# A change to a kernel

A Trainium2 kernel in raw Bass. Each change is traced through the code before it is run; then its result is given, and at the end why.

## The inputs

From the reference program:

~~~python
kernel_name = 'mk_sandwich_d2_jaxref_r8_98d689'
~~~

The reference program's inputs, by name, type and shape:

~~~text
L0_attn_batch: float32 [16, 512, 128]
L0_attn_W_qkv: float32 [128, 384]
L0_attn_u_qkv: float32 [384]
L0_attn_sigma_qkv: float32 [1]
L0_attn_W_proj: float32 [128, 128]
L0_attn_u_proj: float32 [128]
L0_attn_sigma_proj: float32 [1]
L0_ffn_W_gate: float32 [128, 8]
L0_ffn_W1: float32 [8, 128, 512]
L0_ffn_b1: float32 [8, 512]
L0_ffn_W2: float32 [8, 512, 128]
L0_ffn_b2: float32 [8, 128]
L1_attn_Wq: float32 [128, 128]
L1_attn_bq: float32 [128]
L1_attn_Wk: float32 [128, 128]
L1_attn_bk: float32 [128]
L1_attn_Wv: float32 [128, 128]
L1_attn_bv: float32 [128]
L1_attn_Wo: float32 [128, 128]
L1_attn_bo: float32 [128]
L1_attn_pos_emb: float32 [1, 8, 125]
L1_ffn_Win: float32 [128, 64]
L1_ffn_bin_: float32 [64]
L1_ffn_W1: float32 [64, 16]
L1_ffn_b1: float32 [64, 16]
L1_ffn_W2: float32 [64, 16]
L1_ffn_b2: float32 [64]
L1_ffn_Wout: float32 [64, 128]
L1_ffn_bout: float32 [128]
~~~

## The kernel

This version passes the check below. Parts that the changes do not touch are left out, as marked.

~~~python
import concourse.bass as bass
from concourse import mybir
from contextlib import ExitStack
F32 = mybir.dt.float32
BF16 = mybir.dt.bfloat16
ALU = mybir.AluOpType
ACT = mybir.ActivationFunctionType
AX = mybir.AxisListType
P = 128
S, N, D = 16, 512, 128
C = N // P
T = S * C
# ... lines 13 to 15 left out
E, HID = 8, 512
F = HID // P
# ... lines 18 to 26 left out
    def __init__(self, sem, base=0):
        self.sem, self.base, self.n = sem, base, 0
    def __call__(self, instruction, by=1):
# ... lines 30 to 33 left out
def await_(eng, passed, sem, value):
    eng.wait_ge(sem, value)
    eng.sem_inc(passed, 1)
def load_and_prepare(nc, a, t, sem):
# ... lines 38 to 44 left out
    with ExitStack() as ctx:
        def sb(name, shape, dt=F32):
            return ctx.enter_context(nc.sbuf_tensor(name, shape, dt))
        def ps(name):
            return ctx.enter_context(nc.psum_tensor(name, [P, 512], F32))
# ... lines 50 to 60 left out
        half = sb("half", [P, 2])
# ... lines 62 to 87 left out
        with nc.Block() as block:
# ... lines 89 to 155 left out
            def _(dve):
# ... lines 157 to 199 left out
                done(dve.tensor_copy(t.w_kink[:, :], pa[:, :]))
# ... lines 201 to 210 left out
                dve.wait_ge(s_pe, 7)
                dve.tensor_tensor(t.b_out[:, :], pd[:, 224:225], bout_col[:, :], ALU.add).then_inc(s_vec, 1)
R = S // C
# ... lines 214 to 224 stand in the diff
    m.s_columns, m.s_biased = sem("weight_columns_summed"), sem("weights_with_bias")
    m.s_b1, m.s_means = sem("expert_biases_loaded"), sem("mean_weights_set")
    m.s_vec = sem("vector_step_experts")
# ... lines 228 to 233 left out
    m.s_h, m.s_relu, m.s_y = sem("hidden_ready"), sem("relu_done"), sem("expert_product")
    m.s_total, m.s_y1, m.s_x1 = sem("experts_summed"), sem("experts_normalised"), sem("experts_added")
    m.passed = {k: sem("passed2_" + k) for k in ("vector", "scalar", "pool", "sync")}
    passed = m.passed
    m.xn1, m.xn1_t, m.xn1_t2 = sb("xn1", [P, G, D]), sb("xn1_t", [P, N]), sb("xn1_t2", [P, N])
    m.xe, m.hidden, m.total = sb("xe", [P, XE, N]), sb("hidden", [P, 4, N]), sb("total", [P, G, D])
    m.mask_all, m.mask_t = sb("mask_all", [P, E, N]), sb("mask_t", [E, N])
    stats_p, mv_p, rstd_p, shift_p = sb("stats_p", [P, G, 6]), sb("mv_p", [P, G, 2]), sb("rstd_p", [P, G]), sb("shift_p", [P, G])
    stats_e, mv_e, rstd_e, shift_e = sb("stats_e", [P, G, 6]), sb("mv_e", [P, G, 2]), sb("rstd_e", [P, G]), sb("shift_e", [P, G])
# ... lines 243 to 258 stand in the diff
        pool.memset(minus_mean, -1.0 / D).then_inc(m.s_means, 1)
        pool.memset(plus_mean, 1.0 / D).then_inc(m.s_means, 1)
    def pe_columns(pe, e, bank):
# ... lines 262 to 289 left out
    def p_row_root(pool, j):
        if j > 0:
            await_(pool, passed["pool"], m.s_xnp, j)
        p_root(pool, mv_p, rstd_p, shift_p, m.s_var_p, m.s_shift_p, m.s_rstd_p, j)
    def p_sum_root(pool, j):
        if j > 0:
            await_(pool, passed["pool"], m.s_y1, j)
        p_root(pool, mv_e, rstd_e, shift_e, m.s_var_e, m.s_shift_e, m.s_rstd_e, j)
# ... lines 298 to 302 left out
    def pe_turn_rows(pe, j, bank, s_fill):
        pe.wait_ge(m.s_xnp, j + 1)
        for n in range(G):
            mm = pe.transpose(bank[:, n * P:(n + 1) * P], m.xn1[:, n, :], t.ident[:, :])
        mm.then_inc(s_fill, 1)
    def pe_gates(pe, bank, s_fill):
        for n in range(G):
            mm = pe.matmul(bank[:, n * E:(n + 1) * E], m.xn1_t2[:, n * P:(n + 1) * P], t.w_gate[:, :], start=True, stop=True)
        mm.then_inc(s_fill, 1)
# ... lines 312 to 337 left out
    def pe_mask(pe, j, bank, s_fill):
        pe.wait_ge(m.s_mask, j + 1)
        for n in range(G):
            mm = pe.transpose(bank[0:E, n * P:(n + 1) * P], gexp[:, n, :], t.ident[:, :])
        mm.then_inc(s_fill, 1)
# ... lines 343 to 362 left out
    def a_expert_rows(act, j):
        if j > 0:
            await_(act, passed["scalar"], m.s_xe, E * j)
        act.activation(m.xn1_t[:, :], m.xn1_t2[:, :], ACT.Copy, bias=1.0).then_inc(m.s_xt, 1)
    def p_weighted_rows(pool, x):
        j, e = x // E, x % E
        if e == 0:
            await_(pool, passed["pool"], m.s_mask_lo, 16 * j + 16)
            await_(pool, passed["pool"], m.s_xt, j + 1)
        if e == E // 2:
            await_(pool, passed["pool"], m.s_mask_hi, 16 * j + 16)
        if x >= XE:
            await_(pool, passed["pool"], m.s_h, F * (x - XE + 1))
        pool.tensor_tensor(m.xe[:, x % XE, :], m.xn1_t[:, :], m.mask_all[:, e, :], ALU.mult).then_inc(m.s_xe, 1)
# ... lines 377 to 390 left out
    def pe_expert(pe, q, bank):
        j, k = q // (E * F), q % (E * F)
# ... lines 393 to 399 left out
        for n in range(G):
            mm = pe.matmul(bank[:, n * P:(n + 1) * P], m.hidden[:, q % 4, n * P:(n + 1) * P], t.w2[:, k, :],
                           start=False, stop=(k == E * F - 1), skip_group_check=True)
        mm.then_inc(m.s_y, 1)
    def a_total(act, j, bank):
        if j > 0:
            await_(act, passed["scalar"], m.s_x1, j)
        await_(act, passed["scalar"], m.s_y, E * F * (j + 1))
        act.activation(m.total[:, :, :], bank[:, :].rearrange("p (g d) -> p g d", g=G), ACT.Copy).then_inc(m.s_total, 1)
# ... lines 409 to 428 left out
    m.v_row_stats, m.p_row_root, m.a_rows, m.pe_turn_rows = v_row_stats, p_row_root, a_rows, pe_turn_rows
    m.pe_gates, m.v_gates, m.a_gate_exp, m.v_mask, m.pe_mask, m.a_mask = pe_gates, v_gates, a_gate_exp, v_mask, pe_mask, a_mask
    m.d_mask_low, m.d_mask_high, m.a_expert_rows, m.p_weighted_rows = d_mask_low, d_mask_high, a_expert_rows, p_weighted_rows
    m.pe_hidden, m.a_relu, m.pe_expert = pe_hidden, a_relu, pe_expert
    m.a_total, m.v_sum_stats, m.p_sum_root, m.a_sum_scale, m.v_sum_add = a_total, v_sum_stats, p_sum_root, a_sum_scale, v_sum_add
    return m
NQ = 4
PAIRS = H // 2
QUADS = PAIRS // 2
STEPS = 2 * NQ
AHEAD = 14
# ... lines 440 to 448 stand in the diff
def causal_attention(nc, a, t, m, sem):
    scratch = {k: nc.dram_tensor("stack_" + k, [H, PARTS, HD, N], BF16, kind="Internal").ap() for k in "qk"}
    part_of = {"q": [0, 0, 0, 1, 1, 2], "k": [0, 1, 2, 0, 1, 0]}
    x_t = t.x[:, :, :].rearrange("p (c s) d -> p c s d", s=S)
# ... lines 453 to 467 left out
    passed = {k: sem("passed_" + k) for k in ("tensor", "vector", "scalar", "pool", "sync")}
# ... lines 469 to 471 left out
    def fills_of(b):
# ... lines 473 to 475 left out
        if b not in GATES_IN_ROW:
# ... lines 477 to 483 left out
    for b in range(S):
        first_fill.append(first_fill[b] + len(fills_of(b)))
    def fill_no(b, name):
        return before_fills.index(name) if b < 0 else first_fill[b] + fills_of(b).index(name)
    with ExitStack() as ctx:
        def sb(name, shape, dt=F32):
            return ctx.enter_context(nc.sbuf_tensor(name, shape, dt))
        s_bank = ctx.enter_context(nc.psum_tensor("scores", [P, 2, 512], F32))
        st_bank = ctx.enter_context(nc.psum_tensor("turned", [P, 2, 512], F32))
        o_bank = ctx.enter_context(nc.psum_tensor("o_bank", [P, 512], F32))
        misc = ctx.enter_context(nc.psum_tensor("misc", [P, 512], F32))
        h_bank = ctx.enter_context(nc.psum_tensor("hidden_bank", [P, 512], F32))
        y_bank = ctx.enter_context(nc.psum_tensor("experts_bank", [P, 512], F32))
# ... lines 497 to 500 left out
        outs, attn = sb("outs", [P, N]), sb("attn", [P, NQ, D])
        attn_t, rden = sb("attn_t", [P, N]), sb("rden", [P, NQ, 4])
        rest, xn = attn_t, attn_t[:, :].rearrange("p (c d) -> p c d", d=D)
        xn_t, y = sb("xn_t", [P, N]), m.xn1
# ... lines 505 to 508 left out
        def ahead(b, w, s, by):
# ... lines 510 to 513 left out
        def pe_scores(pe, b, par, w, s):
# ... lines 515 to 523 left out
            for e in range(2):
                mm = pe.matmul(s_bank[:, e, width - P:width], t.ident16[:, :], t.causal16[:, :],
                               start=False, stop=True, skip_group_check=True)
            mm.then_inc(s_scores, 1)
# ... lines 528 to 531 left out
        def pe_scores_turned(pe, b, par, w, s):
# ... lines 533 to 536 left out
            for e in range(2):
                pe.wait_ge(s_exp, 64 * b + 16 * w + 2 * s + e + 1)
                pe.matmul(st_bank[:, e, 0:N - kt * P], t.k_stack[64 * e:64 * e + KS + MR, par, u, kt * P:(kt + 1) * P],
                          t.q_stack[64 * e:64 * e + KS + MR, par, u, kt * P:N], start=True, stop=True).then_inc(s_st, 1)
        def pe_values(pe, b, par, w, kt):
# ... lines 542 to 546 left out
            for g in range(4):
                mm = pe.matmul(o_bank[32 * g:32 * g + 32, kt * P:N], t.v_ext[:, par, kt, 4 * w + g, :],
                               probs[:, g, KEYS_AT[kt]:KEYS_AT[kt] + N - kt * P], start=(kt == 0), stop=(kt == NQ - 1),
                               skip_group_check=True)
            mm.then_inc(s_av, 1)
        def pe_turn_outputs(pe, b, w, fill):
            pe.wait_ge(s_o_copied, 4 * b + w + 2)
            pe_fill_wait(pe, fill)
            for qt in range(NQ):
                mm = pe.transpose(misc[:, qt * P:(qt + 1) * P], outs[:, qt * P:(qt + 1) * P], t.ident[:, :])
            mm.then_inc(s_misc, 1)
        def pe_project_in(pe, b, piece, fill):
            pe_fill_wait(pe, fill)
            if piece == 0:
                pe.wait_ge(s_xn, b + 1)
                for c in range(NQ):
                    mm = pe.transpose(misc[:, c * P:(c + 1) * P], xn[:, c, :], t.ident[:, :])
            else:
                mm = pe.matmul(misc[:, :], t.w_qkv[:, (piece - 1) * D:piece * D], xn_t[:, :], start=True, stop=True)
            mm.then_inc(s_misc, 1)
        def pe_project_values(pe, next_fill):
            pe_fill_wait(pe, next_fill)
            for c in range(NQ):
                mm = pe.matmul(misc[:, c * P:(c + 1) * P], xn_t[:, c * P:(c + 1) * P], t.w_qkv[:, 2 * D:3 * D],
                               start=True, stop=True)
            mm.then_inc(s_v, 1)
        def pe_project_out(pe, piece, fill):
            pe_fill_wait(pe, fill)
            for c in range(NQ):
                tile = misc[:, c * P:(c + 1) * P]
                if piece == 0:
                    mm = pe.transpose(tile, attn[:, c, :], t.ident[:, :])
                else:
                    mm = pe.matmul(tile, attn_t[:, c * P:(c + 1) * P], t.w_proj[:, :], start=True, stop=True)
            mm.then_inc(s_misc, 1)
        def pe_row(pe, b, par, first=False, late=False, last=False):
            late, gates = late or last, GATES_IN_ROW.get(b)
            for w in range(QUADS):
                for s in range(STEPS):
                    pe_scores_turned(pe, b, par, w, s)
                    bb, ww, ss = ahead(b, w, s, AHEAD)
                    if not (last and STEPS * w + s + AHEAD >= STEPS * QUADS):
                        pe_scores(pe, bb, par if STEPS * w + s + AHEAD < STEPS * QUADS else 1 - par, ww, ss)
# ... lines 590 to 593 left out
                    if s == 1 and w == 0 and not first:
                        pe_values(pe, b - 1, 1 - par, QUADS - 1, 3)
# ... lines 596 to 603 left out
                    if s == 6 and w > 0:
                        pe_turn_outputs(pe, b, w - 1, fill_no(b, f"turn{w - 1}"))
                    if s == 6 and w == 0 and not first:
                        pe_turn_outputs(pe, b - 1, 3, fill_no(b, "turn3"))
                    if w == 1 and s in (1, 3) and not first:
# ... lines 609 to 619 left out
                    if gates is not None and w == 1 and s == 7:
                        pe_fill_wait(pe, fill_no(b, "mask"))
                        m.pe_mask(pe, gates, misc, s_misc)
# ... lines 623 to 631 stand in the diff
            if s == 0 and not (isinstance(b, int) and 4 * b + w < 2):
                dve.wait_ge(s_mparts, 4 * b + w - 1)
            dve.wait_ge(s_scores, 32 * b + 8 * w + s + 1)
# ... lines 635 to 651 left out
        def v_norm_in(dve, b):
# ... lines 653 to 655 left out
            for c in range(NQ):
                ins = dve.tensor_scalar(xn[:, c, :], x_t[:, c, b, :], mv[:, c, 0:1], rstd[:, c:c + 1],
# ... lines 658 to 671 left out
        def v_out_add(dve, own, b):
# ... lines 673 to 678 left out
            dve.tensor_tensor(x_t[:, :, b, :], x_t[:, :, b, :], y[:, :, :], ALU.add).then_inc(s_row_done, 1)
        def v_row(dve, b, own, first=False, late=False, last=False):
            late, gates = late or last, GATES_IN_ROW.get(b)
            for w in range(QUADS):
                for s in range(STEPS):
                    if not (last and STEPS * w + s + AHEAD >= STEPS * QUADS):
                        v_maxima(dve, *ahead(b, w, s, AHEAD))
                    if s == 7 and (w > 0 or not first):
                        v_norm_outputs(dve, own, (w - 1) % QUADS, fill_no(b, f"turn{(w - 1) % QUADS}"))
# ... lines 688 to 709 left out
                    item = item_at(b, w, s)
# ... lines 711 to 746 left out
        def turned_before(b, w, first):
            if w >= 2:
                return fill_no(b, f"turn{w - 2}")
            if w == 1:
                return None if first else fill_no(b, "turn3")
            return fill_no(b - 1, "turn2")
        def a_row(act, b, par, first=False, late=False, last=False):
            late, gates = late or last, GATES_IN_ROW.get(b)
            for w in range(QUADS):
                for s in range(STEPS):
# ... lines 757 to 759 left out
                    if s == 2 and w > 0:
                        a_copy_outputs(act, b, w - 1, turned_before(b, w, first))
                    if s == 2 and w == 0 and not first:
                        a_copy_outputs(act, b - 1, 3, turned_before(b, w, first))
# ... lines 764 to 767 left out
                    if w == 1 and s == 1 and not first:
                        a_copy_misc(act, attn_t[:, :], fill_no(b, "out0"))
                    if w == 1 and s == 3 and not first:
# ... lines 771 to 775 left out
                    if gates is not None and w == 0 and s == 7:
                        a_copy_misc(act, m.xn1_t2[:, :], fill_no(b, "rows_turned"))
# ... lines 778 to 781 left out
                    if gates == 0 and w == 2 and s == 0:
                        m.a_expert_rows(act, 0)
                    item = item_at(b, w, s)
                    if item is not None and item >= E * F and item % (E * F) == 0:
# ... lines 786 to 794 stand in the diff
                        if k % 4 == 2:
                            u = k // 4
                            act.dma_start(t.w1[:, u, :], a["L0_ffn_W1"][u]).then_inc(t.experts_loaded, 16)
                            act.dma_start(t.w2[:, F * u:F * u + F, :], a["L0_ffn_W2"][u].rearrange("(f p) d -> p f d", p=P))\
# ... lines 799 to 818 left out
        def p_rstd(pool, m, r, which, b):
            await_(pool, passed["pool"], s_var[which], b + 1)
            pool.tensor_scalar(r[:, :], m[:, :, 1], EPS, None, ALU.add).then_inc(s_shifted[which], 1)
            await_(pool, passed["pool"], s_shifted[which], b + 1)
            pool.tensor_tensor(r[:, :], r[:, :], t.minus_half[:, :], ALU.pow).then_inc(s_rstd[which], 1)
# ... lines 824 to 828 left out
        def p_row(pool, b, first=False, late=False, last=False):
            late, gates = late or last, GATES_IN_ROW.get(b)
            for w in range(QUADS):
                for s in range(STEPS):
# ... lines 833 to 837 left out
                    if w == 1 and s == 3 and not late:
                        p_rstd(pool, mv, rstd, "in", b + 2)
                    if w == 1 and s == 6 and not first:
                        p_rstd(pool, mv2, rstd2, "out", b - 1)
                    if w == 2 and s == 5 and not late:
                        p_parts(pool, b + 2, "q", fill_no(b, "in1"))
                    if w == 3 and s == 3 and not late:
# ... lines 845 to 857 stand in the diff
                lo = 64 * e + KS
                sp.dma_start(t.q_stack[lo:lo + MR, par, 2 * w:2 * w + 2, :], mrows[2 * MR * NQ * e:2 * MR * NQ * (e + 1), w % 2, :])\
                  .then_inc(s_mrow[w % 2], 16)
# ... lines 861 to 873 left out
        def d_row(sp, b, par, first=False, late=False, last=False):
# ... lines 875 to 877 left out
            for w in range(1, QUADS):
                d_max_rows(sp, par, w, fill_no(b, f"max{w}"))
                if w == 2 and b in GATES_IN_ROW:
                    m.d_mask_low(sp, GATES_IN_ROW[b], s_misc_read, fill_no(b, "mask") + 2)
                if (b, w) in HIGH_AFTER:
                    m.d_mask_high(sp, HIGH_AFTER[b, w])
# ... lines 884 to 888 left out
            if (b, 0) in HIGH_AFTER:
                m.d_mask_high(sp, HIGH_AFTER[b, 0])
            if not late:
                d_write(sp, b + 2, "k")
        def all_rows(eng, row):
            for b in range(S):
                row(eng, b, b % 2, first=(b == 0), late=(b == S - 2), last=(b == S - 1))
        with nc.Block() as block:
            @block.tensor
            def _(pe):
# ... lines 899 to 905 left out
                for g in range(AHEAD):
                    pe_scores(pe, 0, 0, g // STEPS, g % STEPS)
# ... lines 908 to 910 left out
                pe_values(pe, S - 1, 1, QUADS - 1, 3)
# ... lines 912 to 915 left out
            def _(dve):
# ... lines 917 to 919 left out
                v_stats(dve, own, lambda c: x_t[:, c, 0, :], stats, mv, "in")
# ... lines 921 to 924 left out
                v_stats(dve, own, lambda c: x_t[:, c, 1, :], stats, mv, "in")
# ... lines 926 to 928 left out
                for g in range(AHEAD):
                    v_maxima(dve, 0, g // STEPS, g % STEPS)
                for b in range(S):
                    v_row(dve, b, own, first=(b == 0), late=(b == S - 2), last=(b == S - 1))
# ... lines 933 to 948 left out
            def _(pool):
                m.p_means(pool)
                p_rstd(pool, mv, rstd, "in", 0)
                p_parts(pool, 0, "q", fill_no(-1, "row0_in1"))
                p_parts(pool, 0, "k", fill_no(-1, "row0_in2"))
                p_rstd(pool, mv, rstd, "in", 1)
# ... lines 955 to 957 left out
                for b in range(S):
                    p_row(pool, b, first=(b == 0), late=(b == S - 2), last=(b == S - 1))
                p_rstd(pool, mv2, rstd2, "out", S - 1)
# ... lines 961 to 972 left out
HALVED = (1,)
class Step:
# ... lines 975 to 1006 stand in the diff
    steps = all_steps()
    s_vec_k = sem("vector_step_keys")
    s_vec_m, s_vec_q = sem("vector_step_weights"), sem("vector_step_values")
    s_var1, s_shift1, s_rstd1, s_xn1 = sem("variances1"), sem("shifted1"), sem("inverse_dev1"), sem("rows_normalised1")
    s_var2, s_shift2, s_rstd2, s_xn2 = sem("variances2"), sem("shifted2"), sem("inverse_dev2"), sem("rows_normalised2")
    s_m1, s_m1_read = sem("bank_m1_filled"), sem("bank_m1_read")
    s_m2, s_m2_read = sem("bank_m2_filled"), sem("bank_m2_read")
    s_k, s_k_read = sem("kinks_product"), sem("kinks_read")
    s_in, s_relu2 = sem("inner_product"), sem("inner_relu_done")
    s_y2, s_y2_read = sem("outer_product"), sem("outer_read")
    s_keep, s_xs = sem("rows_kept"), sem("rows_recalled")
    s_lg, s_tanh, s_shifted, s_p = sem("logits_ready"), sem("gates_tanh"), sem("logits_shifted"), sem("weights_exp")
    s_vprod, s_vsum = sem("weighted_values"), sem("weighted_values_summed")
    s_mixed_scaled = sem("projection_normalised")
    s_mixed, s_x2 = sem("mixture_copied"), sem("x_after_last")
    s_out = sem("rows_written")
    passed = {k: sem("passed1_" + k) for k in ("vector", "scalar", "pool", "sync")}
    fills, fill_of = 0, {}
    for step in steps:
        for name, group in (("turn", step.keys), ("low", step.keys), ("high", step.keys),
                            ("rows_turned", step.gates), ("gates", step.gates), ("mask", step.gates)):
            if group is not None:
                fills += 1
                fill_of[name, group] = fills
    with ExitStack() as ctx:
        def sb(name, shape, dt=F32):
            return ctx.enter_context(nc.sbuf_tensor(name, shape, dt))
        banks = [ctx.enter_context(nc.psum_tensor(f"rest_bank{i}", [P, 512], F32)) for i in range(8)]
        h_bank, y_bank, m1, k_bank, y2_bank, m2 = banks[0:2], banks[2], banks[4], banks[5], banks[6], banks[7]
        stats1, mv1, rstd1, shift1 = sb("stats1", [P, G, 6]), sb("mv1", [P, G, 2]), sb("rstd1", [P, G]), sb("shift1", [P, G])
        stats2, mv2, rstd2, shift2 = sb("stats2b", [P, G, 6]), sb("mv2b", [P, G, 2]), sb("rstd2b", [P, G]), sb("shift2", [P, G])
        kv = sb("kv", [P, 2 * S, 2 * D])
        kept, xs = sb("kept", [P, R, N]), sb("xs", [P, N])
        q = sb("q", [P, G, D])
        kinks = sb("kinks", [P, 2 * NPOS, G, H])
        prod = sb("prod", [P, S, D])
        logits, pos, acc = sb("logits", [P, S, G, H]), sb("pos", [P, S, G, H]), sb("acc", [P, S, G, H])
        kterm = logits
        peak, wsum = sb("peak", [P, G * H]), sb("wsum", [P, G * H])
        o, o_t, y2 = sb("o", [P, G, D]), sb("o_t", [P, N]), sb("y2", [P, G, D])
        hidden2 = sb("hidden2", [P, 4, N])
# ... lines 1048 to 1056 left out
        def keys_of(g):
            return kv[:, S * (g // R % 2):S * (g // R % 2) + S, :]
        own_k, own_m, own_q = Ticks(s_vec_k), Ticks(s_vec_m), Ticks(s_vec_q)
        def before_m2(i):
            return 0 if i == 0 else 4 * i - 3
        def pe_fill_wait(pe, name, group):
            pe.wait_ge(s_m1_read, fill_of[name, group])
        def pe_turn_keys(pe, g):
            pe_fill_wait(pe, "turn", g)
            pe.wait_ge(s_xn1, g + 1)
            for j in range(G):
                mm = pe.transpose(m1[:, j * P:(j + 1) * P], m.xn1[:, j, :], t.ident[:, :])
            mm.then_inc(s_m1, 1)
        def pe_keys_values(pe, g, half):
            pe_fill_wait(pe, ("low", "high")[half], g)
            for j in range(2):
                n = 2 * half + j
                mm = pe.matmul(m1[:, j * 2 * D:(j + 1) * 2 * D], m.xn1_t2[:, n * P:(n + 1) * P], t.w_at[:, D:3 * D],
                               start=True, stop=True)
            mm.then_inc(s_m1, 1)
        def pe_queries(pe, i):
            pe.wait_ge(s_xs, i + 1)
            pe.wait_ge(s_m2_read, before_m2(i) + 1)
            for j in range(G):
                mm = pe.matmul(m2[:, j * P:(j + 1) * P], xs[:, j * P:(j + 1) * P], t.w_at[:, 0:D], start=True, stop=True)
            mm.then_inc(s_m2, 1)
        def pe_kinks(pe, i, j):
            pe.wait_ge(s_k_read, 4 * i + j + 1)
            pe.matmul(k_bank[:, :], xs[:, j * P:(j + 1) * P], t.w_kink[:, :], start=True, stop=True).then_inc(s_k, 1)
        def pe_mix(pe, i, j):
            if j == 0:
                pe.wait_ge(s_y2_read, i)
            pe.wait_ge(s_vprod, 4 * (i - 1) + j + 1)
            keys = S // 2 if j in HALVED else S
            for k in range(keys):
                mm = pe.matmul(y2_bank[:, j * P:(j + 1) * P], weighted[j][:, k, :], t.ident[:, :],
                               start=(k == 0), stop=(k == keys - 1), is_transpose=True)
            mm.then_inc(s_vsum, 1)
        def pe_project(pe, i, n2):
            pe.wait_ge(s_m2_read, n2 + 2)
            pe.wait_ge(s_mixed, i)
            for j in range(G):
                mm = pe.matmul(m2[:, j * P:(j + 1) * P], o_t[:, j * P:(j + 1) * P], t.w_o[:, :], start=True, stop=True)
            mm.then_inc(s_m2, 1)
        def pe_turn_last(pe, i, n2):
            pe.wait_ge(s_xn2, i)
            pe.wait_ge(s_m2_read, n2 + 3)
            for j in range(G):
                mm = pe.transpose(m2[:, j * P:(j + 1) * P], o[:, j, :], t.ident[:, :])
            mm.then_inc(s_m2, 1)
        def pe_inner(pe, n2):
            pe.wait_ge(s_m2_read, n2 + 4)
            pe.matmul(m2[:, :], t.w_in[:, :], o_t[:, :], start=True, stop=True).then_inc(s_in, 1)
# ... lines 1110 to 1113 left out
        def pe_turn_result(pe, i):
            pe.wait_ge(s_y2_read, i + 1)
            for j in range(G):
                mm = pe.transpose(m2[:, j * P:(j + 1) * P], z_t[:, j * P:(j + 1) * P], t.ident[:, :])
            mm.then_inc(s_m2, 1)
        def pe_step(pe, step):
            i = step.attend if step.attend is not None else GROUPS
            finish, last = step.finish is not None, step.attend is None
            n2 = before_m2(i) - (1 if last else 0) if finish else None
            for k in range(E * F + 2):
                if step.attend is not None:
                    if k == 3:
                        pe_queries(pe, i)
                    if k in (4, 6, 9, 14):
                        pe_kinks(pe, i, (4, 6, 9, 14).index(k))
                if step.keys is not None:
                    if k == 7:
                        pe_turn_keys(pe, step.keys)
                    if k in (8, 9):
                        pe_keys_values(pe, step.keys, k - 8)
                if step.gates is not None:
                    if k == 13:
                        pe_fill_wait(pe, "rows_turned", step.gates)
                        m.pe_turn_rows(pe, step.gates, m1, s_m1)
                    if k == 15:
                        pe_fill_wait(pe, "gates", step.gates)
                        m.pe_gates(pe, m1, s_m1)
                    if k == 24:
                        pe_fill_wait(pe, "mask", step.gates)
                        m.pe_mask(pe, step.gates, m1, s_m1)
# ... lines 1144 to 1161 left out
        def v_stats(dve, own, rows, st, mv, s_var, s_rstd, before):
            if not (isinstance(before, int) and before == 0):
                await_(dve, passed["vector"], s_rstd, before)
# ... lines 1165 to 1172 left out
        def v_keys_values(dve, g, half):
            dve.wait_ge(s_m1, fill_of[("low", "high")[half], g])
            at = G * (g % (2 * R)) + 2 * half
            dve.tensor_tensor(kv[:, at:at + 2, :], m1[:, :].rearrange("p (g d) -> p g d", g=2),
                              t.b_at[:, D:3 * D].unsqueeze(1).broadcast_to([P, 2, 2 * D]), ALU.add)\
               .then_inc(s_m1_read, 1)
        def v_queries(dve, i):
            dve.wait_ge(s_m2, before_m2(i) + 1)
            dve.tensor_tensor(q[:, :, :], m2[:, :].rearrange("p (g d) -> p g d", g=G),
                              t.b_at[:, 0:D].unsqueeze(1).broadcast_to([P, G, D]), ALU.add).then_inc(s_m2_read, 1)
        def v_kink_heights(dve, i, j):
            dve.wait_ge(s_k, 4 * i + j + 1)
            dve.tensor_tensor(kinks[:, :, j, :], k_bank[:, :].rearrange("p (n h) -> p n h", h=H),
                              t.b_kink[:, :].rearrange("p (n h) -> p n h", h=H), ALU.add).then_inc(s_k_read, 1)
        def v_logits(dve, own, i, j):
            if j == 0:
                dve.wait_ge(s_m2_read, before_m2(i) + 2)
            keys = keys_of(i)[:, :, 0:D]
# ... lines 1191 to 1257 left out
        def v_mixed_stats(dve, own, i, n2):
            dve.wait_ge(s_m2, n2 + 2)
            dve.tensor_tensor(y2[:, :, :], m2[:, :].rearrange("p (g d) -> p g d", g=G),
                              t.b_o[:, :].unsqueeze(1).broadcast_to([P, G, D]), ALU.add).then_inc(s_m2_read, 1)
            dve.wait_ge(s_m2_read, n2 + 3)
            v_stats2(dve, own, i, 1, lambda j: y2[:, j, :])
        def v_mixed_add(dve, own, i):
            g = i - 1
            dve.wait_ge(s_mixed_scaled, i)
# ... lines 1267 to 1269 left out
        def v_last_add(dve, i, n2):
            g = i - 1
            dve.wait_ge(s_m2_read, n2 + 5)
            dve.tensor_tensor(tiles(g), tiles(g), y2[:, :, :], ALU.add).then_inc(s_x2, 1)
        def v_step(dve, step):
            i = step.attend if step.attend is not None else GROUPS
            attend, finish, keys = step.attend is not None, step.finish is not None, step.keys
# ... lines 1277 to 1287 left out
            if step.summed is not None:
                m.v_sum_add(dve, step.summed)
                dve.wait_ge(m.s_x1, step.summed + 1)
# ... lines 1291 to 1296 left out
            if attend:
                v_kink_heights(dve, i, 1)
            if finish:
                v_values(dve, own_q, i, 2)
            if keys is not None:
                v_keys_values(dve, keys, 0)
                v_keys_values(dve, keys, 1)
                dve.wait_ge(s_m1_read, fill_of["high", keys] + 1)
            if finish:
                dve.wait_ge(s_vsum, 4 * (i - 1) + 3)
            if attend:
                v_logits(dve, own_m, i, 0)
            if finish:
                v_values(dve, own_q, i, 3)
            if attend:
# ... lines 1312 to 1314 left out
            if step.gates is not None:
                m.v_gates(dve, step.gates, m1, s_m1, fill_of["gates", step.gates], s_m1_read)
            if finish:
                v_mixed_stats(dve, own_q, i, n2)
            if attend:
                v_kink_heights(dve, i, 3)
                v_logits(dve, own_m, i, 3)
            if finish:
# ... lines 1323 to 1325 left out
            if attend:
# ... lines 1327 to 1330 left out
            if finish:
                dve.wait_ge(s_m2, n2 + 4)
                v_stats2(dve, own_q, i, 3, lambda j: m2[:, j * P:(j + 1) * P])
                v_last_add(dve, i, n2)
        def a_copy(act, dst, bank, s_fill, fill, s_read):
            await_(act, passed["scalar"], s_fill, fill)
            act.activation(dst, bank, ACT.Copy).then_inc(s_read, 1)
# ... lines 1338 to 1344 left out
        def a_inner(act, i, k):
# ... lines 1346 to 1348 left out
            act.activation(hidden2[:, k % 4, :], m2[:, :], ACT.Relu, scale=t.s_in[:, k:k + 1], bias=t.b_in[:, k:k + 1])\
               .then_inc(s_relu2, 1)
        def a_step(act, step):
# ... lines 1352 to 1358 stand in the diff
                    m.a_sum_scale(act, step.summed)
                if k == 6 and keys is not None:
                    a_scale(act, s_rstd1, keys + 1, row(keys), m.xn1, rstd1, shift1).then_inc(s_xn1, 1)
                if k == 7 and keys is not None:
                    a_copy(act, m.xn1_t2[:, :], m1[:, :], s_m1, fill_of["turn", keys], s_m1_read)
                if k == 11 and step.gates is not None:
                    m.a_rows(act, step.gates)
                if k == 13 and step.gates is not None:
                    if keys is not None:
                        await_(act, passed["scalar"], s_keep, keys + 1)
                    a_copy(act, m.xn1_t2[:, :], m1[:, :], s_m1, fill_of["rows_turned", step.gates], s_m1_read)
                if k == 14 and finish:
                    await_(act, passed["scalar"], s_vsum, 4 * i + 1)
                    act.activation(o_t[:, :], y2_bank[:, :], ACT.Copy).then_inc(s_mixed, 1)
                if k == 18 and finish:
                    a_scale2(act, i, 1, lambda j: y2[:, j, :], y2).then_inc(s_mixed_scaled, 1)
                if k == 19 and attend:
# ... lines 1376 to 1379 left out
                if k == 21 and finish:
                    a_scale2(act, i, 2, row(i - 1), o).then_inc(s_xn2, 1)
                    a_copy(act, o_t[:, :], m2[:, :], s_m2, n2 + 3, s_m2_read)
                if INNER_AT <= k < INNER_AT + K2 and finish:
                    a_inner(act, i, k - INNER_AT)
                if k == 20 and step.gates is not None:
# ... lines 1386 to 1399 stand in the diff
            if finish:
                a_scale2(act, i, 3, lambda j: m2[:, j * P:(j + 1) * P], y2).then_inc(s_m2_read, 1)
        def p_rstd(pool, mv, r, nm, s_var, s_pool, s_rstd, number):
            await_(pool, passed["pool"], s_var, number)
            pool.tensor_scalar(nm[:, :], mv[:, :, 0], -1.0, None, ALU.mult)
            pool.tensor_scalar(r[:, :], mv[:, :, 1], EPS, None, ALU.add).then_inc(s_pool, 1)
            await_(pool, passed["pool"], s_pool, 2 * number - 1)
# ... lines 1407 to 1454 stand in the diff
        def d_out(sp, g):
            await_(sp, passed["sync"], s_x2, g + 1)
            sp.dma_start(x_out[:, g // R, G * (g % R):G * (g % R) + G, :], tiles(g)).then_inc(s_out, 16)
        def d_step(sp, step):
            if step.gates is not None:
                m.d_mask_low(sp, step.gates, s_m1_read, fill_of["mask", step.gates] + 1)
                m.d_mask_high(sp, step.gates)
            if step.finish is not None:
                d_out(sp, step.finish)
        with nc.Block() as block:
            @block.tensor
            def _(pe):
                pe.sem_inc(s_y2, 4)
                for step in steps:
                    pe_step(pe, step)
            @block.vector
            def _(dve):
                for step in steps:
                    v_step(dve, step)
            @block.scalar
            def _(act):
                for s, n in ((s_m1_read, 1), (s_m2_read, 1), (s_k_read, 1), (s_y2_read, 1), (s_vsum, 1), (s_rstd2, 1)):
                    act.sem_inc(s, n)
                for step in steps:
# ... lines 1479 to 1486 stand in the diff
                    d_step(sp, step)
                sp.wait_ge(s_out, 16 * GROUPS)
def build(nc, a, out):
    with ExitStack() as ctx:
        class t:
            pass
        def sb(name, shape, dt=F32):
            return ctx.enter_context(nc.sbuf_tensor(name, shape, dt))
        def sem(name):
            return ctx.enter_context(nc.semaphore(name))
        t.x = sb("x", [P, T, D])
        t.ident, t.ident16 = sb("ident", [P, P]), sb("ident16", [P, P], BF16)
        t.w_at, t.b_at = sb("w_at", [P, 3 * D]), sb("b_at", [P, 3 * D])
        t.w_kink, t.b_kink = sb("w_kink", [P, 2 * NPOS * H]), sb("b_kink", [P, 2 * NPOS * H])
        t.w_o, t.b_o = sb("w_o", [P, D]), sb("b_o", [P, D])
        t.w_gate, t.w1, t.w2 = sb("w_gate", [P, E]), sb("w1", [P, E, HID]), sb("w2", [P, E * F, D])
# ... lines 1503 to 1509 left out
        with ExitStack() as first:
            def sb0(name, shape, dt=F32):
                return first.enter_context(nc.sbuf_tensor(name, shape, dt))
# ... lines 1513 to 1515 left out
            t.q_stack, t.k_stack = sb0("q_stack", [P, 2, PAIRS, N], BF16), sb0("k_stack", [P, 2, PAIRS, N], BF16)
# ... lines 1517 to 1530 left out
_OUT = (S, N, D)
# ... lines 1532 to 1546 left out
~~~

## The check

Each version is built for the chip and then run in the instruction-level simulator with its race detector on. The run must end, and the outputs must be finite and agree with the reference within bounds. A version can fail by a data race, a semaphore race, a deadlock, NaN or inf, wrong values, a read of memory that it has not written, or a refusal by the build. The simulator fills memory that was never written with NaN and refuses most reads of bytes that still belong to an earlier tile.

## Change 1, to the kernel above

~~~diff
--- before.py
+++ after.py
@@ -214,11 +214,12 @@
 G = 4
 XE = 4
 GROUPS = C * R
-FIRST_ITEM_ROW, HIDDEN_AT = 3, (0, 2, 3, 5, 7)
-ROW_GROUPS = 8
-ROW_ITEMS = 4 * E * ROW_GROUPS
-GATES_IN_ROW = {2: 0, 3: 1, 5: 2, 6: 3, 8: 4, 9: 5, 11: 6, 13: 7, 15: 8}
-HIGH_AFTER = {(2, 3): 0, (4, 2): 1, (5, 0): 2, (7, 2): 3, (9, 1): 4, (10, 3): 5, (12, 1): 6, (13, 0): 7, (15, 3): 8}
+ORDER = [(0, 0), (1, 0), (0, 1), (1, 1), (0, 2), (1, 2), (0, 3), (1, 3)] + [(c, r) for c in (2, 3) for r in range(R)]
+EARLY = 5
+EARLY_ITEMS = 4 * E * EARLY
+FIRST_ITEM_STEP = 32 * 5 + 24
+GATES_IN_ROW = {5: 0, 6: 1, 9: 2, 10: 3, 13: 4, 14: 5}
+HIGH_AFTER = {(5, 3): 0, (7, 3): 1, (9, 3): 2, (11, 3): 3, (13, 3): 4, (15, 3): 5}
 def experts(nc, a, t, sem, sb):
     class m:
         pass
@@ -243,16 +244,14 @@
     gate, top, shifted, keep = sb("gate", [P, G, E]), sb("top", [P, G, 8]), sb("shifted", [P, G, E]), sb("keep", [P, G, E])
     gexp, gsum = sb("gexp", [P, G, E]), sb("gsum", [P, G])
     mask_scratch = nc.dram_tensor("mask_scratch", [E, N], F32, kind="Internal").ap()
-    x_t = t.x[:, :, :].rearrange("p (c s) d -> p c s d", s=S)
     b1_row = m.mask_all[0:1, :, :]
     minus_mean, plus_mean = m.hidden[:, 3, 0:P], m.hidden[0:1, 3, P:2 * P]
     own = Ticks(m.s_vec)
-    def first_tile(j):
-        return S * ((j - ROW_GROUPS) // 2) + R * (2 + (j - ROW_GROUPS) % 2)
     def block(j):
-        return x_t[:, :, j, :] if j < ROW_GROUPS else t.x[:, first_tile(j):first_tile(j) + G, :]
+        first = S * ORDER[j][0] + G * ORDER[j][1]
+        return t.x[:, first:first + G, :]
     def tile(j, n):
-        return x_t[:, n, j, :] if j < ROW_GROUPS else t.x[:, first_tile(j) + n, :]
+        return t.x[:, S * ORDER[j][0] + G * ORDER[j][1] + n, :]
     def d_biases(sp):
         sp.dma_start(b1_row, a["L0_ffn_b1"].rearrange("(o e) h -> o e h", o=1)).then_inc(m.s_b1, 16)
     def p_means(pool):
@@ -440,9 +439,8 @@
 KEYS_AT = [0, 512, 896, 1152]
 TRI = 1280
 def item_at(b, w, s):
-    if b < FIRST_ITEM_ROW or s not in HIDDEN_AT:
-        return None
-    return len(HIDDEN_AT) * (QUADS * (b - FIRST_ITEM_ROW) + w) + HIDDEN_AT.index(s)
+    g = STEPS * (QUADS * b + w) + s - FIRST_ITEM_STEP
+    return g // 2 if g >= 0 and g % 2 == 0 else None
 def step_before(b, w, s):
     g = STEPS * (QUADS * b + w) + s - 1
     return g // (STEPS * QUADS), g // STEPS % QUADS, g % STEPS
@@ -623,9 +621,9 @@
                     if b == 1 and s in (0, 4):
                         m.pe_columns(pe, 2 * w + s // 4, h_bank)
                     before, item = item_at(*step_before(b, w, s)), item_at(b, w, s)
-                    if before is not None and before < ROW_ITEMS:
+                    if before is not None and before < EARLY_ITEMS:
                         m.pe_expert(pe, before, y_bank)
-                    if item is not None and item < ROW_ITEMS:
+                    if item is not None and item < EARLY_ITEMS:
                         m.pe_hidden(pe, item, h_bank, item)
         def v_maxima(dve, b, w, s):
             qt, p = NQ - 1 - s // 2, s % 2
@@ -786,9 +784,9 @@
                         m.a_total(act, item // (E * F) - 1, y_bank)
                     if item is not None and item >= E * F and item % (E * F) == 2:
                         m.a_sum_scale(act, item // (E * F) - 1)
-                    if item is not None and item % (E * F) == 22:
+                    if item is not None and item % (E * F) == 28:
                         m.a_expert_rows(act, item // (E * F) + 1)
-                    if item is not None and item < ROW_ITEMS:
+                    if item is not None and item < EARLY_ITEMS:
                         m.a_relu(act, item, h_bank)
                     if first:
                         k = STEPS * w + s
@@ -845,13 +843,13 @@
                         p_parts(pool, b + 2, "k", fill_no(b, "in2"))
                     if gates is not None and w == 0 and s == 3:
                         m.p_row_root(pool, gates)
-                    if gates == 0 and w == 3 and s in (2, 4):
-                        m.p_weighted_rows(pool, s // 2 - 1)
+                    if gates == 0 and w == 2 and s == 6:
+                        m.p_weighted_rows(pool, 0)
                     item = item_at(b, w, s)
                     if item is not None and item >= E * F and item % (E * F) == 1:
                         m.p_sum_root(pool, item // (E * F) - 1)
-                    if item is not None and item % F == 0 and item // F + 2 < E * ROW_GROUPS:
-                        m.p_weighted_rows(pool, item // F + 2)
+                    if item is not None and item % F == 2 and item < EARLY_ITEMS:
+                        m.p_weighted_rows(pool, item // F + 1)
         def d_max_rows(sp, par, w, fill):
             await_(sp, passed["sync"], s_misc_read, fill + 2)
             for e in range(2):
@@ -975,32 +973,30 @@
     def __init__(self, first_item=None, items=0, summed=None, keys=None, gates=None, attend=None, finish=None):
         self.first_item, self.items, self.summed, self.keys = first_item, items, summed, keys
         self.gates, self.attend, self.finish = gates, attend, finish
+    def index_at(self, k):
+        if self.items == 16:
+            return k if k < 16 else None
+        if self.items == 24:
+            return 3 * (k // 4) + k % 4 if k < 32 and k % 4 < 3 else None
+        return None
     def hidden_at(self, k):
-        if self.items == 32 and k < 32:
-            return self.first_item + k
-        if self.items == 16 and k < 32 and k % 2 == 0:
-            return self.first_item + k // 2
-        return None
+        n = self.index_at(k)
+        return None if n is None else self.first_item + n
     def product_at(self, k):
-        if self.items == 32 and k >= 2:
-            return self.first_item + k - 2
-        if self.items == 16 and k >= 3 and k % 2 == 1:
-            return self.first_item + (k - 3) // 2
-        return None
+        n = self.index_at(k)
+        if n is None and self.items:
+            n = {16: {16: 16, 17: 17}, 24: {32: 24, 33: 25}}[self.items].get(k)
+        return None if n is None or n < 2 else self.first_item + n - 2
 def all_steps():
-    half = lambda n: 32 * (ROW_GROUPS + 2) + 16 * n
-    steps = [Step(32 * ROW_GROUPS, 32, keys=0, gates=9),
-             Step(32 * (ROW_GROUPS + 1), 32, summed=8, keys=1, gates=10),
-             Step(half(0), 16, summed=9, keys=2)]
+    item = EARLY_ITEMS
+    steps = [Step(item, 16, keys=0, gates=6), Step(item + 16, 16, keys=1),
+             Step(item + 32, 16, summed=5, keys=2, gates=7), Step(item + 48, 16)]
+    gates = {0: 8, 1: 9, 3: 10, 4: 11, 5: 12, 7: 13, 8: 14, 9: 15}
+    summed = {0: 6, 2: 7, 3: 8, 4: 9, 6: 10, 7: 11, 8: 12, 10: 13, 11: 14, 12: 15}
     for i in range(GROUPS + 1):
-        step = Step(keys=i + 3 if i < GROUPS - 3 else None, attend=i if i < GROUPS else None, finish=i - 1 if i > 0 else None)
-        if i < 11:
-            step.first_item, step.items = half(i + 1), 16
-        if i % 2 == 0 and i <= 8:
-            step.gates = 11 + i // 2
-        if i % 2 == 1 and i <= 11:
-            step.summed = 10 + i // 2
-        steps.append(step)
+        steps.append(Step(item + 64 + 24 * i, 24 if i < 12 else 0, summed=summed.get(i),
+                          keys=i + 3 if i < GROUPS - 3 else None, gates=gates.get(i),
+                          attend=i if i < GROUPS else None, finish=i - 1 if i > 0 else None))
     return steps
 def experts_and_mixing(nc, a, t, m, sem, out):
     x_out = out.rearrange("s (c p) d -> p c s d", p=P)
@@ -1352,7 +1348,7 @@
             i = step.attend if step.attend is not None else GROUPS
             attend, finish, keys = step.attend is not None, step.finish is not None, step.keys
             n2 = before_m2(i) - (0 if attend else 1) if finish else None
-            if step.summed is not None:
+            if step.summed == GROUPS - 1:
                 m.a_total(act, step.summed, y_bank)
             for k in range(E * F):
                 if k == 5 and step.summed is not None:
@@ -1386,14 +1382,16 @@
                     m.a_gate_exp(act, step.gates)
                 if k == 24 and step.gates is not None:
                     m.a_mask(act, m1, s_m1, fill_of["mask", step.gates], s_m1_read)
-                if k == 29 and step.gates is not None:
-                    m.a_expert_rows(act, step.gates)
                 if k == 31 and finish:
                     await_(act, passed["scalar"], s_y2, 8 * (i - 1) + 12)
                     act.activation(z_t[:, :], y2_bank[:, :], ACT.Identity, bias=t.b_out[:, 0:1]).then_inc(s_y2_read, 1)
                 item = step.hidden_at(k)
+                if item is not None and item % (E * F) == 28 and item < E * F * (GROUPS - 1):
+                    m.a_expert_rows(act, item // (E * F) + 1)
                 if item is not None:
                     m.a_relu(act, item, h_bank[item % 2])
+                if item is not None and item % (E * F) == 1 and item > EARLY_ITEMS + 1:
+                    m.a_total(act, item // (E * F) - 1, y_bank)
             if attend:
                 await_(act, passed["scalar"], s_shifted, i + 1)
                 act.activation(acc[:, :, :, :], acc[:, :, :, :], ACT.Exp).then_inc(s_p, 1)
@@ -1407,48 +1405,45 @@
             pool.tensor_tensor(r[:, :], r[:, :], t.minus_half[:, :], ALU.pow).then_inc(s_pool, 1)
             await_(pool, passed["pool"], s_pool, 2 * number)
             pool.tensor_tensor(nm[:, :], nm[:, :], r[:, :], ALU.mult).then_inc(s_rstd, 1)
-        def p_step(pool, step):
+        def p_step(pool, step, before):
             i = step.attend if step.attend is not None else GROUPS
             finish, keys = step.finish is not None, step.keys
-            first = step.first_item // F if step.items else None
-            ahead = range(first + 2, first + step.items // F + 2) if step.items else []
-            following = [x for x in ahead if x // E > first // E and step.gates is not None]
-            ahead = [x for x in ahead if x // E == first // E]
             norm2 = lambda n: p_rstd(pool, mv2, rstd2, shift2, s_var2, s_shift2, s_rstd2, 3 * (i - 1) + n)
-            if step.first_item == F * E * ROW_GROUPS:
-                m.p_weighted_rows(pool, first)
-                m.p_weighted_rows(pool, first + 1)
-            if step.attend is not None:
-                if i > 0:
-                    await_(pool, passed["pool"], s_k, 4 * i)
-                pool.tensor_copy(xs[:, :], kept[:, i % R, :]).then_inc(s_xs, 1)
-            for x in ahead[0:1]:
-                m.p_weighted_rows(pool, x)
-            if step.summed is not None:
-                m.p_sum_root(pool, step.summed)
-            if keys is not None:
-                if keys > 0:
-                    await_(pool, passed["pool"], s_xn1, keys)
-                p_rstd(pool, mv1, rstd1, shift1, s_var1, s_shift1, s_rstd1, keys + 1)
-            for x in ahead[1:2]:
-                m.p_weighted_rows(pool, x)
-            if keys is not None:
-                await_(pool, passed["pool"], s_m1_read, fill_of["turn", keys] + 1)
-                pool.tensor_copy(kept[:, keys % R, :], m.xn1_t2[:, :]).then_inc(s_keep, 1)
-            if step.gates is not None:
-                m.p_row_root(pool, step.gates)
-            for x in ahead[2:3]:
-                m.p_weighted_rows(pool, x)
-            if finish:
-                await_(pool, passed["pool"], s_m2_read, before_m2(i) + 1)
-                norm2(1)
-            for x in ahead[3:]:
-                m.p_weighted_rows(pool, x)
-            if finish:
-                await_(pool, passed["pool"], s_mixed_scaled, i)
-                norm2(2)
-            for x in following:
-                m.p_weighted_rows(pool, x)
+            for k in range(E * F + 2):
+                if k == 0 and step.attend is not None:
+                    if i > 0:
+                        await_(pool, passed["pool"], s_k, 4 * i)
+                    pool.tensor_copy(xs[:, :], kept[:, i % R, :]).then_inc(s_xs, 1)
+                if k == 2 and step.summed is not None:
+                    m.p_sum_root(pool, step.summed)
+                if k == 5 and keys is not None:
+                    if keys > 0:
+                        await_(pool, passed["pool"], s_xn1, keys)
+                    p_rstd(pool, mv1, rstd1, shift1, s_var1, s_shift1, s_rstd1, keys + 1)
+                if k == 9 and keys is not None:
+                    await_(pool, passed["pool"], s_m1_read, fill_of["turn", keys] + 1)
+                    pool.tensor_copy(kept[:, keys % R, :], m.xn1_t2[:, :]).then_inc(s_keep, 1)
+                if k == 9 and step.gates is not None:
+                    m.p_row_root(pool, step.gates)
+                if k == 16 and finish:
+                    await_(pool, passed["pool"], s_m2_read, before_m2(i) + 1)
+                    norm2(1)
+                if k == 20 and finish:
+                    await_(pool, passed["pool"], s_mixed_scaled, i)
+                    norm2(2)
+                item = step.hidden_at(k)
+                if item is not None:
+                    x = item // F
+                    if item % (E * F) == 0 and x > E * EARLY and before is not None and before.gates == x // E:
+                        m.p_weighted_rows(pool, x)
+                        m.p_weighted_rows(pool, x + 1)
+                    if item == EARLY_ITEMS:
+                        m.p_weighted_rows(pool, x + 1)
+                    if item % F == 0 and (x + 2) % E > 1:
+                        m.p_weighted_rows(pool, x + 2)
+                    if item % (E * F) == 30 and item < E * F * (GROUPS - 1) and step.gates != x // E + 1:
+                        m.p_weighted_rows(pool, x + 1)
+                        m.p_weighted_rows(pool, x + 2)
             if finish:
                 await_(pool, passed["pool"], s_xn2, i)
                 norm2(3)
@@ -1479,8 +1474,8 @@
                     a_step(act, step)
             @block.gpsimd
             def _(pool):
-                for step in steps:
-                    p_step(pool, step)
+                for before, step in zip([None] + steps, steps):
+                    p_step(pool, step, before)
             @block.sync
             def _(sp):
                 for step in steps:
~~~

### Trace

1. The hunks in order.
- Constants: `ORDER`, `EARLY = 5`, `EARLY_ITEMS = 160`, `FIRST_ITEM_STEP = 184`, new `GATES_IN_ROW` and `HIGH_AFTER`.
- `block`/`tile`: group j becomes chunk c, rows 4r..4r+3 of `t.x`.
- `item_at`: one item every second step.
- `pe_row`: the bound becomes `EARLY_ITEMS` (`h_bank`, `y_bank`).
- `a_row`: `a_expert_rows` at item%32 == 28 (`xn1_t`, read from `xn1_t2`).
- `p_row`: `xe` productions re-timed.
- `Step`/`all_steps`: 16- and 24-item steps, new `keys`, `gates`, `summed`.
- `a_step`: `a_total` and `a_expert_rows` become item-driven; the k == 29 call goes.
- `p_step`: a k loop with item-driven `p_weighted_rows`.
- Pool block: passes the previous step.

2. Row items. g = step - 184. Item 0 is at step 184 (row 5, w 3, s 0), item 80 at 344, item 159 at 502, and items 160 to 163 at 504 to 510. `EARLY_ITEMS` cuts the hidden work at 160. Items 160, 161 and 162 still trigger `a_total(4)`, `p_sum_root(4)` and `a_sum_scale(4)`. The old schedule had 13·20 = 260 items against a bound of 256, so it also had four tail items. The DVE lines that use `item` are left out.

3. Are a group's rows finished when its gates run in the rows? Group 0 is (0,0), rows 0 to 3, with gates in row 5. Group 2 is (0,1), rows 4 to 7, row 9. Group 4 is (0,2), rows 8 to 11, row 13. Groups 1, 3 and 5 follow one row later. Row b's output is handled during row b+1, so the last rows needed (3, 7, 11) are handled in rows 4, 8 and 12. The order fits. The DVE wait itself is left out.

4. Does `xn1_t2` still hold group j when `a_expert_rows(j)` reads it in the rows? ACT writes it at w 0, s 7 of the gate row: steps 167, 199, 295, 327, 423 and 455 for groups 0 to 5. The reads are at 176 (group 0), then at items 28, 60, 92, 124 and 156, which are steps 240, 304, 368, 432 and 496. Each read falls between its own write and the next one. Closed by these numbers.

5. `xe` order in the rows. x = 0 is at step 182, then `item % F == 2` gives x = item//4 + 1: item 2 gives 1, item 78 gives 20, item 158 gives 40. For group 1, `a_expert_rows(1)` waits `m.s_xe` ≥ 8, and x = 7 is issued at item 26, before item 28. For x = 4, `await_(pool, passed["pool"], m.s_h, F * (x - XE + 1))` asks for 4 at item 14. Met.

6. Mask DMAs in the rows. Low masks are queued at w 2 of rows 5, 6, 9, 10, 13 and 14; high masks at w 3 of rows 5, 7, 9, 11, 13 and 15. Group 3's high mask (row 11, step 376) comes after x = 23 (item 90, step 364) and before x = 28 (item 110, step 404). Group 5's is at step 504, after x = 39 (item 154, step 492). Every high precedes the next low, so one `mask_scratch` can serve. The waits inside `d_mask_low` and `d_mask_high` are left out, but no cycle appears in this order.

7. Step items. Step 0 has 160–175, step 1 176–191, step 2 192–207, step 3 208–223. Then i = 0 starts at 224 and each i takes 24: i = 1 at 248, i = 2 at 272, i = 6 at 368, i = 11 at 488–511. Total 16·32 = 512, correct. `index_at` for 24 gives n = 3·(k//4) + k%4, so k = 5 gives 4, k = 16 gives 12, and k = 30 gives 23. Products lag two slots; k = 32 and 33 give n = 24 and 25, the products of n = 22 and 23. All products are covered.

8. Does `a_total` meet its `summed` step? Item 193 (step 2, k 1) gives total 5 with `summed=5`. Item 225 (i = 0, k 1) gives 6; 257 (i = 1, k 12) gives 7, summed at i = 2; 289 (i = 2, k 22) gives 8, summed at 3; 321 gives 9 at 4; 385 (i = 6) gives 11 at 7; 481 (i = 10) gives 14 at 11. Total 15 runs at the start of i = 12. `item > EARLY_ITEMS + 1` excludes total 4, already issued in the rows. At i = 6, total 11 (k 22) waits `m.s_x1` ≥ 11, the sum of group 10, whose ACT part ran at k 5. No cycle.

9. Keys against sums. Keys 3 at i = 0 is (0,3), expert group 6, summed in the same step; keys 13, 14 and 15 likewise share their step. `v_step` does `m.v_sum_add(...)` and then `dve.wait_ge(m.s_x1, step.summed + 1)`. The keys' `v_stats` call lies in left-out lines, so this order stays unsettled.

10. Pool production in the steps. Item 160 gives 41 and 42; 164 gives 43; 176 gives 46; 180 gives 47; 184 and 188 give nothing. Item 190 (`step.gates` None) gives 48 and 49, and 192 gives 50. In i = 3, gates 10 equals the next group at item 318, so it is skipped, and item 320 gives 80 and 81 through `before.gates`, and 82 through `item % F == 0`. No x is missed or repeated at these boundaries.

11. Step 4's question again, for the steps: what does `xn1_t2` hold when `a_expert_rows(6)` runs? The gates of group 6 are in step 0, where at k 13 ACT writes `a_copy(act, m.xn1_t2[:, :], m1[:, :], s_m1, fill_of["rows_turned", step.gates], s_m1_read)`. The read comes at item 188. Step 1 is `Step(item + 16, 16, keys=1)` with items 176–191, so 188 is n = 12, k = 12 of step 1. Step 1 has keys, so at its k 7 the same ACT stream runs `a_copy(act, m.xn1_t2[:, :], m1[:, :], s_m1, fill_of["turn", keys], s_m1_read)`. That replaces group 6's turned rows with the turned rows of key group 1, five slots before the read.

12. Could the new rows be the same data? Keys 1 is (0,1), batch rows 4–7 after its expert sum; group 6 is ORDER[6] = (0,3), batch rows 12–15. The tokens differ. `a_expert_rows` reads only `m.xn1_t2`, and `p_weighted_rows` multiplies `m.xn1_t` by the mask of group 6. Experts thus process foreign rows under group 6's gate. The removed line `if k == 29 and step.gates is not None:` did this copy in the gate's own step, before the next keys.

13. Other groups.
- Group 7: gates in step 2, read in step 3 (item 220), which has no keys: sound.
- Group 8: item 252, i = 1, k 5, before k 7: sound.
- Group 9: gates at i = 1; item 284 is at i = 2, n 12, k 16, after keys 5 at k 7: overwritten.
- Group 10: item 316, i = 3, n 20, k 26, its own gate step: sound.
- Groups 11 (k 5), 13 (own step) and 14 (k 5) are sound.
- Groups 12 (item 380, i = 6, keys 9) and 15 (item 476, i = 10, keys 13) are overwritten.

14. Would this show first as a race? Write and read both sit on ACT, whose queue the Trainium skill's PSUM page calls strict FIFO; its Vector page warns that a same-engine read-after-write can be stale without a semaphore. Here PE's `pe_keys_values` at k 8 waits for `s_m1_read` after the copy, later PE hidden products follow, and ACT's relus use those products before k 12. The left-out relu lines presumably hold the `s_h` wait. That orders the overwrite before the read, so the data is wrong but ordered and finite.

15. Weighing. The possible order fault of step 9 is unproved. No deadlock cycle was found. The overwrite of `xn1_t2` is certain on every schedule, since both instructions are in one in-order stream, and it feeds the wrong tokens to the experts for groups 6, 9, 12 and 15, a quarter of the tokens. All values stay finite. The forecast is a run that ends with values outside the bounds.

Verdict before the run: it gives wrong values (chance of passing: 6 in 100).

### Result

The version failed with a data race.

~~~text
RaceCondition: Single-core race (core 0)
READ(xe) without proper synchronization with prior op WRITE(xe) which is Pool instruction #1081, but this READ is only synchronized with Pool instructions through #1074.
Prior Instruction I-31321 :  PL TensorTensor out=[dt.float32@xe_set:[[2048, 128], [1, 512]]] in=[dt.float32@xn1_t_set:[[512, 128], [1, 512]], dt.float32@mask_all_set:[[4096, 128], [1, 512]]] op=AluOpType.mult  update:S[expert_rows_weighted]++1
Current Instruction I-20743 :  PE Matmult wait:S[relu_done]>=255 out=[dt.float32@rest_bank0_set:[[512, 128], [1, 512]]] in=[dt.float32@xe_set:[[2048, 128], [1, 512]], dt.float32@w1_set:[[4096, 128], [1, 128]]] start_tensor_calc=True stop_tensor_calc=True tile_size=(128, 128) tile_position=(0, 0)  update:S[hidden_ready]++1
~~~

## Trying a fix

The message says PE's matmul, with `relu_done` ≥ 255, reads `xe` while Pool write #1081 is unordered; PE is covered only through Pool #1074. The wait is likely item 256's, x = 64. Item 254 lies in i = 1 (`gates` 9), so the item-30 line issues x = 64 and 65. Item 256 is in the same step, whose `before.gates` is 8, so the change's `before` line issues both again. The first copies satisfy PE's count. Groups 9, 11, 12, 14 and 15 repeat likewise; only groups 10 and 13 need the deferred pair, at items 320 and 416, each its step's first item. A repair can demand that position. Steps 11 and 13 found a separate overwrite of `xn1_t2` for groups 6, 9, 12 and 15: `a_expert_rows` must read before the k 7 key copy.

~~~diff
--- before.py
+++ after.py
@@ -1354,4 +1354,6 @@
                 if k == 5 and step.summed is not None:
                     m.a_sum_scale(act, step.summed)
+                if k == 6 and keys is not None and step.gates is None and step.first_item < E * F * (GROUPS - 1):
+                    m.a_expert_rows(act, step.first_item // (E * F) + 1)
                 if k == 6 and keys is not None:
                     a_scale(act, s_rstd1, keys + 1, row(keys), m.xn1, rstd1, shift1).then_inc(s_xn1, 1)
@@ -1387,5 +1389,5 @@
                     act.activation(z_t[:, :], y2_bank[:, :], ACT.Identity, bias=t.b_out[:, 0:1]).then_inc(s_y2_read, 1)
                 item = step.hidden_at(k)
-                if item is not None and item % (E * F) == 28 and item < E * F * (GROUPS - 1):
+                if item is not None and item % (E * F) == 28 and item < E * F * (GROUPS - 1) and (keys is None or step.gates is not None):
                     m.a_expert_rows(act, item // (E * F) + 1)
                 if item is not None:
@@ -1435,5 +1437,5 @@
                 if item is not None:
                     x = item // F
-                    if item % (E * F) == 0 and x > E * EARLY and before is not None and before.gates == x // E:
+                    if item == step.first_item and item % (E * F) == 0 and x > E * EARLY and before is not None and before.gates == x // E:
                         m.p_weighted_rows(pool, x)
                         m.p_weighted_rows(pool, x + 1)
~~~

Each x is now issued once, so `s_xe` matches its tile. The early row copies fall in step 1 and i = 2, 6 and 10, for groups 6, 9, 12 and 15. Their last preceding x is issued by Pool k 4 or 5, its own `m.s_h` wait needing only hidden items of the step before, and the following `a_scale` orders the read before the k 7 overwrite. The risk is a fault in the left-out DVE order or mask waits, hidden until now. A pass is somewhat likelier than a failure. Chance of passing: 66 in 100.

The patched version passed the check.

The run confirms that issuing each x once ends the reported race and that the patched program ends in bounds; it was not run on a chip. The patch cures the repeated writes. The two ACT hunks follow from the code, but no run tested them alone.

## Why change 1 failed

The rule is that each write into an `xe` slot must follow the reads of what the slot held, and that a read must be ordered after the latest write of its bytes. Before the change, Pool's `ahead` and `following` lists split one range of x, so each x was issued once.

A repeated x has no protection. The second write of 64 asks again for the mask, for `m.s_xt` and for `m.s_h` at 4·61 = 244, all already past, and none of these waits for the PE readers of 64 in slot 0.

From the code, a chip could be harmed too (not run; the PE wait on `m.s_xe` is in left-out lines). The repeated bytes are equal, but the count is two ahead, so a wait for x = 66 can pass before xe slot 2 is written.

The trace in hindsight. Step 10 stopped short. At the group boundaries in the steps it checked only groups 6 and 10, yet closed with "No x is missed or repeated at these boundaries". That would cover the other groups only if the item-30 branch and the item-0 branch excluded each other. They are sure to do so only when item 0 opens a new step: one tests `step.gates`, the other `before.gates`. Step 7 had already placed i = 1 at 248, which puts items 254 and 256 in one step.

The fault of steps 11 to 13 follows from the printed code, but no run shows it, since the race was reported instead. The patched version removes both. Step 15 therefore ranked a real but unreported fault first.

To carry over. When a rewritten schedule gives one producer several guarded call sites, tabulate every index over the whole schedule, at group boundaries inside a step as well as between steps, and check that it is issued exactly once; a repeat can rewrite a slot still in use, and it pushes the counting semaphore ahead of the data.
